# A change to a kernel

A Trainium2 kernel in Tile for eight cores. Each change is traced through the code before it is run; then its result is given, and at the end why.

## The inputs

From the reference program:

~~~python
kernel_name = 'mk_adj_preln_d2_adj_r2_8a7747'
~~~

The reference program's inputs, by name, type and shape, before any split over the cores:

~~~text
x: bfloat16 [1354, 128]
adj: bfloat16 [1354, 1354]
L0_gnn_weight: bfloat16 [128, 128]
L0_gnn_bias: bfloat16 [128]
L1_gnn_Wq: bfloat16 [1024, 128]
L1_gnn_Wk: bfloat16 [1024, 128]
L1_gnn_Wv: bfloat16 [1024, 128]
L1_gnn_Wo: bfloat16 [128, 1024]
~~~

## The kernel

This version passes the check below. Lines that stand in the diff are not repeated here, as marked.

~~~python
import math
import concourse.bass as bass
from concourse import mybir, bass_isa
from concourse.masks import make_identity
BF = mybir.dt.bfloat16
F32 = mybir.dt.float32
AF = mybir.ActivationFunctionType
OP = mybir.AluOpType
AX = mybir.AxisListType
ET = mybir.EngineType
N = 1354
D = 128
H = 8
NT = 11
TAIL = N - 128 * (NT - 1)
HPC = 16
GPC = HPC * N
R = 170
GP = R * 128
QC = 452
AC = 339
ATMAX = 0.5 * math.log(1.996 / 0.004)
SCALE = D ** -0.5
QKLIM = (40.0 / SCALE) ** 2
ADJLIM = 15.0 ** 2
def input_shard_spec():
    return {}
def tsz(t):
    return 128 if t < NT - 1 else TAIL
def kernel(tc, ins, outs):
    nc = tc.nc
    x, adj = ins["x"], ins["adj"]
    W, bias = ins["L0_gnn_weight"], ins["L0_gnn_bias"]
    Wo = ins["L1_gnn_Wo"]
    out = outs[0]
    V_, S_, P_, T_ = nc.vector, nc.scalar, nc.gpsimd, nc.tensor
    pid = nc.sync.partition_id()
    r0 = nc.sync.snap(pid * 169 + (pid // 4), min_val=0, max_val=1184)
    off = nc.sync.snap((pid % 4) * 32, min_val=0, max_val=96)
    import contextlib
    with contextlib.ExitStack() as es:
        cs = es.enter_context(tc.sbuf_pool(name="cs", bufs=1))
        ps = es.enter_context(tc.psum_pool(name="ps", bufs=2))
        dr = es.enter_context(tc.tile_pool(name="dr", bufs=1, space=bass.MemoryType.DRAM))
        es2 = contextlib.ExitStack()
        pr = es2.enter_context(tc.sbuf_pool(name="pr", bufs=1))
        def pS(dtype=F32):
            if dtype is F32:
                return ps.tile([128, 3, 512], F32, name="S", tag="S")
            return ps.tile([128, 3072], BF, name="Sb", tag="S")
        def pA(dtype=F32):
# ... lines 52 to 307 stand in the diff
        x1m = cs.tile([128, 2, D], F32, name="x1m")
        P_.tensor_scalar_mul(x1m[:, 0, :], x1[:, 0, :], mcol[:])
        st2 = cs.tile([128, 2, 6], F32, name="st2")
        mv2 = cs.tile([128, 2, 2], F32, name="mv2")
        h1 = cs.tile([128, 2, D], BF, name="h1")
# ... lines 313 to 321 stand in the diff
        p = pA(BF)
# ... lines 323 to 420 stand in the diff
        def slow_path():
            with tc.For_i(0, HPC, 1) as hd:
# ... lines 423 to 441 stand in the diff
                    for gi in range(3):
                        w_ = QC if gi < 2 else 450
                        T_.matmul(s[0:k, gi, 0:w_], lhsT=qh[:, n * 128:n * 128 + k], rhs=kh[:, gi * QC:gi * QC + w_],
                                  start=True, stop=True)
                    ar = wk.tile([128, 3, QC], BF, name="far", bufs=1)
                    V_.memset(ar[:, 2, 448:452], 0.0)
                    nc.sync.dma_start(out=ar[0:k].rearrange("p a b -> p (a b)")[:, 0:N], in_=adj[n * 128:n * 128 + k, :])
                    sc = wk.tile([128, 3 * QC], F32, name="fsc", bufs=1)
                    for gi in range(3):
                        w_ = QC if gi < 2 else 450
                        V_.scalar_tensor_tensor(sc[0:k, gi * QC:gi * QC + w_], ar[0:k, gi, 0:w_], 2.0 / SCALE,
                                                s[0:k, gi, 0:w_], OP.mult, OP.add)
                    mx = wk.tile([128, 1], F32, name="fmx", bufs=1)
                    V_.reduce_max(mx[0:k], sc[0:k, 0:N], axis=AX.X)
                    V_.tensor_scalar_mul(mx[0:k], mx[0:k], -SCALE)
                    pb = wk.tile([128, N], BF, name="fpb", bufs=1)
                    S_.activation(pb[0:k], sc[0:k, 0:N], AF.Exp, scale=SCALE, bias=mx[0:k])
                    pt_ = wk.tile([128, NT, 128], BF, name="fpt", bufs=1)
                    p = pS(BF)
                    for t in range(NT):
                        m = tsz(t)
                        T_.transpose(p[0:m, t * 128:t * 128 + k], pb[0:k, t * 128:t * 128 + m], ident[0:k, 0:k])
                    for t in range(NT):
                        m = tsz(t)
                        V_.tensor_copy(pt_[0:m, t, 0:k], p[0:m, t * 128:t * 128 + k])
                    a = pS()[:, 0, :]
                    for t in range(NT):
                        m = tsz(t)
                        T_.matmul(a[0:32, 0:k], lhsT=vv[0:m, t, :], rhs=pt_[0:m, t, 0:k], start=(t == 0), stop=(t == NT - 1))
                    ot = wk.tile([9, 128], BF, name="fot", bufs=1)
                    V_.tensor_copy(ot[:, 0:k], a[0:9, 0:k])
                    nc.sync.dma_start(out=dO[9:18, bass.ds(hb + (96 + n * 128), k)], in_=ot[:, 0:k])
        def guard():
            f = nc.values_load(flag[:], min_val=0, max_val=1)
# ... lines 476 to 481 stand in the diff
            n_ = 128 if b == 0 else 42
            fs = nc.sync.value_load(flag[:], min_val=0, max_val=1)
            dv = dO[bass.ds(fs * 9, 9), bass.ds(96 - off, GP)].rearrange("e (r j) -> r e j", j=128)
            oi = wk.tile([128, 9, 128], BF, name=f"oi{b}", bufs=1)
# ... lines 486 to 493 stand in the diff
            rc = wk.tile([128, 128], F32, name=f"rc{b}", bufs=1)
            V_.tensor_scalar_max(rc[:, 0:n_], p[:, 0:n_], 1e-36)
            V_.reciprocal(rc[:, 0:n_], rc[:, 0:n_])
            yield
            p = pA(BF)
            for h in range(H):
                T_.transpose(p[:, h * 128:h * 128 + n_], oi[0:n_, h, :], ident[0:n_, 0:n_])
            oT = wk.tile([128, H, 128], BF, name=f"oT{b}", bufs=1)
            V_.tensor_mul(oT[:, :, 0:n_], p[:].rearrange("p (h r) -> p h r", h=H)[:, :, 0:n_],
                          rc[:, 0:n_].unsqueeze(1).to_broadcast([128, H, n_]))
            yield
            p = pA()
            for h in range(H):
                T_.matmul(p[0:n_, 0:D], lhsT=oT[:, h, 0:n_], rhs=woT[:, h, :], start=(h == 0), stop=(h == H - 1))
            ys = wk.tile([128, D], BF, name=f"ys{b}", bufs=1)
            if b == 1:
                P_.memset(ys[:], 0.0)
            V_.tensor_add(ys[0:n_], p[0:n_, 0:D], x1m[:, 0, :] if b == 0 else x1[0:n_, 1, :])
            ev = wk.tile([128, 8, D], BF, name=f"ev{b}", bufs=1)
            with tc.collective(replica_groups=[list(range(8))], shared_outs=[ev[:]], sems=1) as cc:
                (recv,) = cc.sems
                cc.remote_dma_broadcast_einops(ev[:], ys[:], remote_sem=recv, repeat="R p f -> S p R f")
                cc.wait_inc(recv, 16, acquire=[ev[:]])
            every[b] = ev
            if b == 0:
# ... lines 519 to 537 stand in the diff
        def av(i):
            hd, t = units[i]
            m = tsz(t)
            if t == 0:
                acc[hd] = pA()
# ... lines 543 to 549 stand in the diff
                V_.tensor_copy(ot[:], a[:, 0:AC])
                for c in range(4):
                    ln = AC if c < 3 else N - 3 * AC
# ... lines 553 to 563 stand in the diff
                s = pS()
                for gi in range(3):
                    T_.matmul(s[0:m, gi, 0:QC], lhsT=kT[32 * gi:32 * gi + H, hd, t * 128:t * 128 + m],
                              rhs=qT[32 * gi:32 * gi + H, hd, :], start=True, stop=True, tile_position=(32 * gi, 0))
                pe = wk.tile([128, 3 * QC], BF, name="pe", bufs=3)
                S_.activation(pe[0:m].rearrange("p (a b) -> p a b", b=QC), s[0:m, :, 0:QC], AF.Exp, scale=SCALE)
# ... lines 570 to 579 stand in the diff
                av(i)
        for _ in project(1):
            pass
~~~

## The check

Each version is built for the chip and then run in the instruction-level simulator with its race detector on. The run must end, and the outputs must be finite and agree with the reference within bounds. A version can fail by a data race, a semaphore race, a deadlock, NaN or inf, wrong values, a read of memory that it has not written, or a refusal by the build. The simulator fills memory that was never written with NaN and refuses most reads of bytes that still belong to an earlier tile. Tile gives a tile its slot at its first write; tiles of one tag take their slots in the order in which the code first writes them, while other ready work may be reordered; a deadlock over slots is found when the kernel is built.

## Change 1, to the kernel above

~~~diff
--- before.py
+++ after.py
@@ -52,256 +52,274 @@
             if dtype is F32:
                 return ps.tile([128, 512], F32, name="A", tag="A")
             return ps.tile([128, 1024], BF, name="Ab", tag="A")
-        xs = pr.tile([128, NT, D], BF, name="xs")
-        V_.memset(xs[:, NT - 1, :], 0.0)
-        nc.sync.dma_start(out=xs[:, 0:NT - 1, :], in_=x[0:1280, :].rearrange("(t p) d -> p t d", p=128))
-        nc.sync.dma_start(out=xs[0:TAIL, NT - 1, :], in_=x[1280:N, :])
+        xo = cs.tile([128, 2, D], BF, name="xo")
+        V_.memset(xo[:], 0.0)
         Ws = cs.tile([128, D], BF, name="Ws")
         nc.scalar.dma_start(out=Ws[:], in_=W[:, :])
-        bcol = cs.tile([128, 1], BF, name="bcol")
-        nc.scalar.dma_start(out=bcol[:], in_=bias[:].rearrange("(p o) -> p o", o=1))
         brow = cs.tile([128, D], BF, name="brow")
-        nc.scalar.dma_start(out=brow[:], in_=bias[:].rearrange("(o d) -> o d", o=1).partition_broadcast(128)
-                            if False else bias[:].partition_broadcast(128))
-        xo = cs.tile([128, 2, D], BF, name="xo")
-        V_.memset(xo[:], 0.0)
+        nc.scalar.dma_start(out=brow[:], in_=bias[:].partition_broadcast(128))
+        S_.preload_act_table_set("natural_log_exp_and_others")
+        nc.sync.dma_start(out=xo[:, 0, :], in_=x[bass.ds(r0, 128), :])
+        nc.sync.dma_start(out=xo[0:42, 1, :], in_=x[bass.ds(r0 + 128, 42), :])
         ao = pr.tile([128, 2, N], BF, name="ao")
         nc.sync.dma_start(out=ao[:, 0, :], in_=adj[bass.ds(r0, 128), :])
-        nc.sync.dma_start(out=ao[0:1, 1, :], in_=adj[bass.ds(r0 + 169, 1), :])
-        nc.sync.dma_start(out=ao[1:42, 1, :], in_=adj[bass.ds(r0 + 128, 41), :])
-        nc.sync.dma_start(out=xo[:, 0, :], in_=x[bass.ds(r0, 128), :])
-        nc.sync.dma_start(out=xo[0:1, 1, :], in_=x[bass.ds(r0 + 169, 1), :])
-        nc.sync.dma_start(out=xo[1:42, 1, :], in_=x[bass.ds(r0 + 128, 41), :])
+        nc.sync.dma_start(out=ao[0:42, 1, :], in_=adj[bass.ds(r0 + 128, 42), :])
         ad = pr.tile([128, NT, N], BF, name="ad")
         for k in range(5):
             nc.sync.dma_start(out=ad[:, 2 * k:2 * k + 2, :],
                               in_=adj[256 * k:256 * k + 256, :].rearrange("(t p) m -> p t m", p=128))
         nc.sync.dma_start(out=ad[0:TAIL, NT - 1, :], in_=adj[1280:N, :])
+        ident = cs.tile([128, 128], BF, name="ident")
+        make_identity(nc, ident[:])
+        hp = cs.tile([128, 4], F32, name="hp")
+        P_.memset(hp[:], 0.5)
+        hm = cs.tile([128, 2], F32, name="hm")
+        P_.memset(hm[:], -0.5)
+        xt = cs.tile([128, 2, D + 2], BF, name="xt")
+        P_.memset(xt[:], 0.0)
+        sup = cs.tile([128, 2, D], F32, name="sup")
+        P_.memset(sup[:], 0.0)
         wraw = {}
-        for nm in ("q", "k", "v"):
+        for nm in ("k", "q", "v"):
             w = pr.tile([128, H, D], BF, name="w" + nm)
-            nc.scalar.dma_start(out=w[:], in_=ins["L1_gnn_W" + nm][:, :].rearrange("(j h) d -> j h d", h=H))
+            pat = "(h j) d -> j h d" if nm == "v" else "(j h) d -> j h d"
+            nc.gpsimd.dma_start(out=w[:], in_=ins["L1_gnn_W" + nm][:, :].rearrange(pat, h=H))
             wraw[nm] = w
         wo = cs.tile([128, 128, H], BF, name="wo")
-        nc.scalar.dma_start(out=wo[:], in_=Wo[:, :].rearrange("o (j h) -> o j h", h=H))
-        ident = cs.tile([128, 128], BF, name="ident")
-        make_identity(nc, ident[:])
+        nc.gpsimd.dma_start(out=wo[:], in_=Wo[:, :].rearrange("o (j h) -> o j h", h=H))
         qT = cs.tile([128, HPC, QC], BF, name="qT")
         P_.memset(qT[:, :, 450:452], 0.0)
         kT = cs.tile([128, HPC, N], BF, name="kT")
-        Vt = cs.tile([128, NT, HPC, 32], BF, name="Vt")
-        P_.memset(Vt[:], 0.0)
-        P_.memset(Vt[:, :, :, 8:9], 1.0)
         E = cs.tile([128, NT, 3 * QC], BF, name="E")
         P_.memset(E[:, :, N:], 0.0)
-        fill = cs.tile([18, 128], BF, name="fill")
-        P_.memset(fill[:], 0.0)
         mrow = cs.tile([1, 4], F32, name="mrow")
         P_.memset(mrow[:], 0.0)
         P_.memset(mrow[:, 0:1], 1.0)
+        mcol = cs.tile([128, 1], F32, name="mcol")
+        P_.memset(mcol[:], 1.0)
+        fill = cs.tile([18, 128], BF, name="fill")
+        P_.memset(fill[:], 0.0)
+        bnd = cs.tile([128, 8], F32, name="bnd")
+        P_.memset(bnd[:], 0.0)
+        Vt = cs.tile([128, HPC, NT, 32], BF, name="Vt")
+        P_.memset(Vt[:], 0.0)
+        P_.memset(Vt[:, :, :, 8:9], 1.0)
         dm = dr.tile([4, 1], F32, name="dm")
         nc.gpsimd.dma_start(out=dm[:, :].rearrange("a b -> b a"), in_=mrow[:])
-        mcol = cs.tile([128, 1], F32, name="mcol")
-        P_.memset(mcol[:], 1.0)
-        dq = {nm: dr.tile([H, GP], BF, name="d" + nm) for nm in "qkv"}
+        nc.gpsimd.dma_start(out=mcol[0:1, :], in_=dm[bass.ds(nc.gpsimd.partition_id() % 4, 1), :])
+        dqa = {nm: dr.tile([H, 16384], BF, name="da" + nm) for nm in "qk"}
+        dq = {nm: dr.tile([H, GP], BF, name="d" + nm) for nm in "qk"}
+        dvn = dr.tile([GP, H], BF, name="dvn")
         dO = dr.tile([18, GP + 96], BF, name="dO")
         nc.gpsimd.dma_start(out=dO[:, 0:96], in_=fill[:, 0:96])
         nc.gpsimd.dma_start(out=dO[:, 96 + GPC:GP + 96], in_=fill[:, 0:GP - GPC])
-        nc.sync.dma_start(out=mcol[0:1, :], in_=dm[bass.ds(pid % 4, 1), :])
-        lnb = cs.tile([128, 1], F32, name="lnb")
-        P_.memset(lnb[:], -20.0 * math.log(2.0))
         _c = [0]
-        def col(n=NT):
+        def col(n=2, dt=F32):
             _c[0] += 1
-            return cs.tile([128, n], F32, name=f"c{_c[0]}")
-        st = cs.tile([128, NT, 6], F32, name="st")
-        mv = cs.tile([128, NT, 2], F32, name="mv")
-        for t in range(NT):
-            V_.bn_stats(st[:, t, :], xs[:, t, :])
-            V_.bn_aggr(mv[:, t, :], st[:, t, :])
-        g = pr.tile([128, NT, D], BF, name="g")
-        for t in range(NT):
-            V_.tensor_scalar(g[:, t, :], xs[:, t, :], mv[:, t, 0:1], 0.0, OP.subtract, OP.max)
-        sq = cs.tile([128, NT * 2], F32, name="sq")
-        V_.tensor_scalar_add(sq[:, 0:NT], mv[:, :, 1], 1e-5)
-        gg = pr.tile([128, NT, D], F32, name="gg")
-        V_.tensor_mul(gg[:], g[:], g[:])
-        V_.reduce_sum(sq[:, NT:], gg[:], axis=AX.X)
-        bsq = cs.tile([128, D], F32, name="bsq")
-        bn2 = col(1)
-        V_.tensor_mul(bsq[:], brow[:], brow[:])
-        V_.reduce_sum(bn2[:], bsq[:], axis=AX.X)
-        bnv = col(1)
-        S_.activation(bnv[:], bn2[:], AF.Sqrt)
-        V_.tensor_scalar_max(bnv[:], bnv[:], 1e-15)
-        bth = col(1)
-        S_.activation(bth[:], bnv[:], AF.Tanh)
+            return cs.tile([128, n], dt, name=f"c{_c[0]}")
+        def div(o, a, b):
+            q = col(a.shape[1])
+            V_.reciprocal(q[:], b[:])
+            V_.tensor_mul(o[:], a[:], q[:])
+        man = es.enter_context(tc.manual_schedule(engines={ET.PE, ET.Activation, ET.DVE}))
+        blocks = ((0, 128), (128, R))
+        junk = cs.tile([128, D], F32, name="junk")
+        junk2 = cs.tile([128, D], F32, name="junk2")
+        st = cs.tile([128, 2, 6], F32, name="st")
+        mv = cs.tile([128, 2, 2], F32, name="mv")
+        g = cs.tile([128, 2, D], BF, name="g")
+        for b in range(2):
+            V_.bn_stats(st[:, b, :], xo[:, b, :])
+        for b in range(2):
+            V_.bn_aggr(mv[:, b, :], st[:, b, :])
+        for b in range(2):
+            V_.tensor_scalar(g[:, b, :], xo[:, b, :], mv[:, b, 0:1], 0.0, OP.subtract, OP.max)
+        ve, rve, sg, xn2 = col(), col(), col(), col()
+        V_.tensor_scalar_add(ve[:], mv[:, :, 1], 1e-5)
+        V_.reciprocal(rve[:], ve[:])
+        pW = pA(BF)
+        T_.transpose(pW[:, 0:128], Ws[:], ident[:])
+        pg = pA(BF)
+        for b in range(2):
+            T_.transpose(pg[:, b * 128:b * 128 + 128], g[:, b, :], ident[:])
+        gT = cs.tile([128, 256], BF, name="gT")
+        V_.tensor_copy(gT[:], pg[:, 0:256])
+        WTx = cs.tile([128, D + 1], BF, name="WTx")
+        S_.activation(WTx[:, 0:128], pW[:, 0:128], AF.Copy)
+        bn2, bnv, bt, b0, b1, bth, bf_, y2, y21 = [col(1) for _ in range(9)]
+        V_.scalar_tensor_tensor(junk2[:], brow[:], 1.0, brow[:], OP.mult, OP.mult, accum_out=bn2[:])
+        P_.tensor_tensor(bnv[:], bn2[:], hp[:, 0:1], OP.pow)
+        P_.tensor_scalar_max(bnv[:], bnv[:], 1e-15)
+        r, xn = col(), col()
+        P_.tensor_tensor(r[:], rve[:], hp[:, 0:2], OP.pow)
+        S_.activation(bt[:], bnv[:], AF.Exp, scale=-2.0)
+        V_.tensor_scalar(b0[:], bt[:], -1.0, 1.0, OP.mult, OP.add)
+        V_.tensor_scalar_add(b1[:], bt[:], 1.0)
+        div(bth, b0, b1)
         V_.tensor_scalar_min(bth[:], bth[:], 0.996)
-        bf_ = col(1)
-        V_.reciprocal(bf_[:], bnv[:])
-        V_.tensor_mul(bf_[:], bf_[:], bth[:])
-        y2 = col(1)
+        div(bf_, bth, bnv)
         V_.tensor_mul(y2[:], bth[:], bth[:])
-        hbc = cs.tile([128, 1], BF, name="hbc")
-        V_.tensor_mul(hbc[:], bcol[:], bf_[:])
         hbr = cs.tile([128, D], F32, name="hbr")
         V_.tensor_scalar_mul(hbr[:], brow[:], bf_[:])
-        WTx = cs.tile([128, D + 1], BF, name="WTx")
-        p = pA(BF)
-        T_.transpose(p[:, 0:128], Ws[:], ident[:])
-        V_.tensor_copy(WTx[:, 0:128], p[:, 0:128])
-        p = pA()
-        T_.matmul(p[:, 0:1], lhsT=Ws[:], rhs=hbc[:], start=True, stop=True)
-        V_.tensor_copy(WTx[:, 128:129], p[:, 0:1])
-        gT = pr.tile([128, NT * 128], BF, name="gT")
-        p = pS(BF)
-        for t in range(NT):
-            T_.transpose(p[:, t * 128:t * 128 + 128], g[:, t, :], ident[:])
-        S_.activation(gT[:, 0:704], p[:, 0:704], AF.Copy)
-        V_.tensor_copy(gT[:, 704:], p[:, 704:1408])
-        Gp = [pS(), pS()]
-        def G(t, a, b):
-            return Gp[t // 6][:, (t % 6) // 2, (t % 2) * 160 + a:(t % 2) * 160 + b]
-        for t in range(NT):
-            T_.matmul(G(t, 0, 129), lhsT=gT[:, t * 128:t * 128 + 128], rhs=WTx[:], start=True, stop=True)
+        V_.tensor_scalar_add(y21[:], y2[:], 1.0)
+        zc = col(1)
+        V_.scalar_tensor_tensor(junk2[:], WTx[:, 0:128], 1.0, hbr[:], OP.mult, OP.mult, accum_out=zc[:])
+        V_.tensor_copy(WTx[:, 128:129], zc[:])
+        for b in range(2):
+            S_.activation(junk[:], g[:, b, :], AF.Square, accum_out=sg[:, b:b + 1])
+        Gp = pA()
+        for b in range(2):
+            T_.matmul(Gp[:, 160 * b:160 * b + 129], lhsT=gT[:, b * 128:b * 128 + 128], rhs=WTx[:], start=True, stop=True)
         gq = col()
-        junk = cs.tile([128, D], F32, name="junk")
-        for t in range(NT):
-            S_.activation(junk[:], G(t, 0, 128), AF.Square, accum_out=gq[:, t:t + 1])
-        dh0 = col()
-        for i, (a, b) in enumerate(((0, 6), (6, 11))):
-            n_ = b - a
-            src = Gp[i][:, :, 0:320].rearrange("p a (b c) -> p a b c", c=160)[:, :, :, 128]
-            if n_ == 6:
-                V_.tensor_copy(dh0[:, 0:6].rearrange("p (a b) -> p a b", b=2), src)
+        for b in range(2):
+            S_.activation(junk[:], Gp[:, 160 * b:160 * b + 128], AF.Square, accum_out=gq[:, b:b + 1])
+        V_.tensor_mul(xn2[:], sg[:], rve[:])
+        V_.tensor_scalar_max(xn2[:], xn2[:], 1e-30)
+        P_.tensor_tensor(xn[:], xn2[:], hp[:, 0:2], OP.pow)
+        mxn2, mxn, imx, dh2, k0, ixn = [col() for _ in range(6)]
+        V_.tensor_mul(mxn2[:], gq[:], rve[:])
+        V_.tensor_scalar_max(mxn2[:], mxn2[:], 1e-30)
+        P_.tensor_tensor(mxn[:], mxn2[:], hp[:, 0:2], OP.pow)
+        def artanh2(src, cap):
+            nd, ln, o = col(4), col(4), col()
+            V_.tensor_scalar(nd[:, 0:2], src, cap, 1.0, OP.min, OP.add)
+            V_.tensor_scalar(nd[:, 2:4], src, cap, 1.0, OP.min, OP.subtract)
+            V_.tensor_scalar_mul(nd[:, 2:4], nd[:, 2:4], -1.0)
+            S_.activation(ln[:], nd[:], AF.Ln)
+            V_.tensor_sub(o[:], ln[:, 0:2], ln[:, 2:4])
+            return o
+        at1 = artanh2(xn[:], 0.99999988)
+        div(k0, at1, xn)
+        s2, tt, t1, t0, al, k1 = [col() for _ in range(6)]
+        V_.tensor_mul(s2[:], mxn[:], k0[:])
+        S_.activation(tt[:], s2[:], AF.Exp, scale=-1.0)
+        V_.reciprocal(imx[:], mxn[:])
+        dsrc = Gp[:, 0:320].rearrange("p (b c) -> p b c", c=160)[:, :, 128]
+        V_.scalar_tensor_tensor(dh2[:], dsrc, 2.0, r[:], OP.mult, OP.mult)
+        V_.tensor_mul(k1[:], imx[:], dh2[:])
+        V_.tensor_scalar(t0[:], tt[:], -1.0, 1.0, OP.mult, OP.add)
+        V_.tensor_scalar_add(t1[:], tt[:], 1.0)
+        div(al, t0, t1)
+        V_.tensor_scalar_min(al[:], al[:], 0.996)
+        xy2, x2, Ap, Q, q_, P1, u_, w_, den, rd, rd2, am = [col() for _ in range(12)]
+        V_.tensor_mul(xy2[:], al[:], k1[:])
+        V_.tensor_mul(x2[:], al[:], al[:])
+        V_.tensor_mul(am[:], al[:], imx[:])
+        V_.tensor_scalar_add(Ap[:], xy2[:], y21[:])
+        V_.tensor_scalar(Q[:], x2[:], -1.0, 1.0, OP.mult, OP.add)
+        V_.scalar_tensor_tensor(q_[:], x2[:], y2[:], xy2[:], OP.mult, OP.add)
+        V_.tensor_mul(P1[:], Ap[:], al[:])
+        V_.tensor_mul(u_[:], Ap[:], xy2[:])
+        V_.tensor_scalar(den[:], q_[:], 1.0, 1e-15, OP.add, OP.max)
+        V_.tensor_mul(P1[:], P1[:], P1[:])
+        V_.scalar_tensor_tensor(w_[:], Q[:], y2[:], u_[:], OP.mult, OP.add)
+        V_.reciprocal(rd[:], den[:])
+        V_.tensor_mul(w_[:], w_[:], Q[:])
+        V_.tensor_mul(rd2[:], rd[:], rd[:])
+        h2, hn, ac, bc, ihn, ra = [col() for _ in range(6)]
+        V_.tensor_add(h2[:], P1[:], w_[:])
+        V_.tensor_mul(h2[:], h2[:], rd2[:])
+        V_.tensor_scalar_max(h2[:], h2[:], 1e-30)
+        P_.tensor_tensor(hn[:], h2[:], hp[:, 0:2], OP.pow)
+        V_.tensor_mul(ac[:], Ap[:], am[:])
+        V_.tensor_mul(rd2[:], r[:], rd[:])
+        V_.tensor_mul(ac[:], ac[:], rd2[:])
+        V_.tensor_mul(bc[:], Q[:], rd[:])
+        V_.tensor_scalar_mul(ac[:], ac[:], 0.5)
+        V_.tensor_scalar_mul(bc[:], bc[:], 0.5)
+        at2_ = artanh2(hn[:], 0.996)
+        V_.reciprocal(ihn[:], hn[:])
+        V_.tensor_mul(ra[:], at2_[:], ihn[:])
+        V_.tensor_mul(ac[:], ac[:], ra[:])
+        V_.tensor_mul(xt[:, :, D], bc[:], ra[:])
+        for b, (c0, c1) in enumerate(blocks):
+            V_.tensor_scalar_mul(xt[0:c1 - c0, b, 0:D], Gp[0:c1 - c0, 160 * b:160 * b + 128], ac[0:c1 - c0, b:b + 1])
+        xe = cs.tile([128, 8, 2 * (D + 2)], BF, name="xe")
+        with tc.collective(replica_groups=[list(range(8))], shared_outs=[xe[:]], sems=1) as cc:
+            (recv,) = cc.sems
+            cc.remote_dma_broadcast_einops(xe[:], xt[:].rearrange("p b f -> p (b f)"), remote_sem=recv,
+                                           repeat="R p f -> S p R f")
+            cc.wait_inc(recv, 16, acquire=[xe[:]])
+        aoT = pr.tile([128, 16, R], BF, name="aoT")
+        for b in range(2):
+            p = pS(BF)
+            pv = p[:].rearrange("p (t c) -> p t c", c=256)
+            kk = (128, 42)[b]
+            for c in range(8):
+                m0 = 169 * c + c // 4 + 128 * b
+                T_.transpose(pv[0:kk, c, 0:128], ao[:, 0, m0:m0 + kk], ident[:])
+                T_.transpose(pv[0:kk, c, 128:R], ao[0:42, 1, m0:m0 + kk], ident[0:42, 0:42])
+            if b == 0:
+                S_.activation(aoT[0:kk, 8 * b:8 * b + 8, :], pv[0:kk, 0:8, 0:R], AF.Copy)
             else:
-                V_.tensor_copy(dh0[:, 6:10].rearrange("p (a b) -> p a b", b=2), src[:, 0:2, :])
-                V_.tensor_copy(dh0[:, 10:11], src[:, 2, 0:1])
-        sr = cs.tile([128, NT * 2], F32, name="sr")
-        S_.activation(sr[:], sq[:], AF.Sqrt)
-        gqr = col()
-        S_.activation(gqr[:], gq[:], AF.Sqrt)
-        r = col()
-        V_.reciprocal(r[:], sr[:, 0:NT])
-        xn = col()
-        V_.tensor_mul(xn[:], sr[:, NT:], r[:])
-        V_.tensor_scalar_max(xn[:], xn[:], 1e-15)
-        mxn = col()
-        V_.tensor_mul(mxn[:], gqr[:], r[:])
-        V_.tensor_scalar_max(mxn[:], mxn[:], 1e-15)
-        imx = col()
-        V_.reciprocal(imx[:], mxn[:])
-        dh = col()
-        V_.tensor_mul(dh[:], dh0[:], r[:])
-        xc = col()
-        V_.tensor_scalar_min(xc[:], xn[:], 0.99999988)
-        def artanh2(dst, src):
-            dn, nu = col(), col()
-            V_.tensor_scalar(dn[:], src, -1.0, 1.0, OP.mult, OP.add)
-            V_.reciprocal(dn[:], dn[:])
-            V_.scalar_tensor_tensor(nu[:], src, 1.0, dn[:], OP.add, OP.mult)
-            S_.activation(dst, nu[:], AF.Ln)
-        at2 = col()
-        artanh2(at2[:], xc[:])
-        ixn = col()
-        V_.reciprocal(ixn[:], xn[:])
-        s2 = col()
-        V_.tensor_mul(s2[:], mxn[:], ixn[:])
-        V_.tensor_mul(s2[:], s2[:], at2[:])
-        tt = col()
-        S_.activation(tt[:], s2[:], AF.Exp, scale=-1.0)
-        t1, al = col(), col()
-        V_.tensor_scalar_add(t1[:], tt[:], 1.0)
-        V_.reciprocal(t1[:], t1[:])
-        V_.tensor_scalar(al[:], tt[:], -1.0, 1.0, OP.mult, OP.add)
-        V_.tensor_mul(al[:], al[:], t1[:])
-        V_.tensor_scalar_min(al[:], al[:], 0.996)
-        am, xy, x2, den, A, B = [col() for _ in range(6)]
-        V_.tensor_mul(am[:], al[:], imx[:])
-        V_.tensor_mul(xy[:], am[:], dh[:])
-        V_.tensor_mul(x2[:], al[:], al[:])
-        e1 = col()
-        V_.tensor_scalar(e1[:], xy[:], 2.0, 1.0, OP.mult, OP.add)
-        V_.scalar_tensor_tensor(den[:], x2[:], y2[:], e1[:], OP.mult, OP.add)
-        V_.tensor_scalar_max(den[:], den[:], 1e-15)
-        V_.reciprocal(den[:], den[:])
-        V_.scalar_tensor_tensor(A[:], e1[:], y2[:], am[:], OP.add, OP.mult)
-        V_.tensor_mul(A[:], A[:], den[:])
-        V_.tensor_scalar(B[:], x2[:], -1.0, 1.0, OP.mult, OP.add)
-        V_.tensor_mul(B[:], B[:], den[:])
-        w1, w2, w3 = col(), col(), col()
-        V_.tensor_mul(w1[:], A[:], mxn[:])
-        V_.tensor_mul(w1[:], w1[:], w1[:])
-        V_.tensor_mul(w2[:], A[:], dh[:])
-        V_.tensor_mul(w3[:], B[:], y2[:].to_broadcast([128, NT]))
-        V_.scalar_tensor_tensor(w3[:], w2[:], 2.0, w3[:], OP.mult, OP.add)
-        V_.tensor_mul(w3[:], w3[:], B[:])
-        V_.tensor_add(w1[:], w1[:], w3[:])
-        V_.tensor_scalar_max(w1[:], w1[:], 1e-30)
-        hn = col()
-        S_.activation(hn[:], w1[:], AF.Ln, scale=float(2.0 ** 40))
-        S_.activation(hn[:], hn[:], AF.Exp, scale=0.5, bias=lnb[:])
-        hc, at, ra = col(), col(), col()
-        V_.tensor_scalar_min(hc[:], hn[:], 0.996)
-        artanh2(at[:], hc[:])
-        V_.reciprocal(ra[:], hn[:])
-        V_.scalar_tensor_tensor(ra[:], at[:], 0.5, ra[:], OP.mult, OP.mult)
-        ac = col()
-        V_.tensor_mul(ac[:], A[:], r[:])
-        V_.tensor_mul(ac[:], ac[:], ra[:])
-        xt = pr.tile([128, NT, D + 1], BF, name="xt")
-        V_.tensor_mul(xt[:, :, D], B[:], ra[:])
-        for t in range(NT):
-            if t % 2:
-                S_.activation(xt[:, t, 0:D], G(t, 0, 128), AF.Copy, scale=ac[:, t:t + 1])
-            else:
-                V_.tensor_scalar_mul(xt[:, t, 0:D], G(t, 0, 128), ac[:, t:t + 1])
-        aoT = pr.tile([128, NT, R], BF, name="aoT")
-        p = pS(BF)
-        pv = p[:].rearrange("p (t c) -> p t c", c=256)
-        for t in range(NT):
+                V_.tensor_copy(aoT[0:kk, 8 * b:8 * b + 8, :], pv[0:kk, 0:8, 0:R])
+        wT = {}
+        def flip(nm):
+            w = pr.tile([128, H * 128], BF, name="wT" + nm)
+            p = pA(BF)
+            for h in range(H):
+                T_.transpose(p[:, h * 128:h * 128 + 128], wraw[nm][:, h, :], ident[:])
+            V_.tensor_copy(w[:], p[:])
+            wT[nm] = w
+        def e_step(t):
             m = tsz(t)
-            T_.transpose(pv[0:m, t, 0:128], ao[:, 0, t * 128:t * 128 + m], ident[:])
-            T_.transpose(pv[0:m, t, 128:R], ao[0:42, 1, t * 128:t * 128 + m], ident[0:42, 0:42])
-        V_.tensor_copy(aoT[:, 0:10, :], pv[:, 0:10, 0:R])
-        V_.tensor_copy(aoT[0:TAIL, 10, :], pv[0:TAIL, 10, 0:R])
-        sp = pS()
-        for b, (c0, c1) in enumerate(((0, 128), (128, R))):
-            for t in range(NT):
-                m = tsz(t)
-                T_.matmul(sp[0:c1 - c0, b, 0:D + 1], lhsT=aoT[0:m, t, c0:c1], rhs=xt[0:m, t, :],
-                          start=(t == 0), stop=(t == NT - 1))
-        sup = cs.tile([128, 2, D], F32, name="sup")
-        P_.memset(sup[:], 0.0)
+            p = pS(BF)
+            for n in range(NT):
+                k = tsz(n)
+                T_.transpose(p[0:m, n * 128:n * 128 + k], ad[0:k, n, t * 128:t * 128 + m], ident[0:k, 0:k])
+            S_.activation(E[0:m, t, 0:N], p[0:m, 0:N], AF.Exp, scale=2.0)
+        for nm in "kqv":
+            flip(nm)
+        e_step(0)
+        e_step(1)
+        e_step(2)
+        pd = pA()
+        def d_step(t):
+            m = tsz(t)
+            for n in range(NT):
+                k = tsz(n)
+                T_.matmul(pd[0:m, 0:m], lhsT=ad[0:k, n, t * 128:t * 128 + m], rhs=ad[0:k, n, t * 128:t * 128 + m],
+                          start=(t == 0 and n == 0), stop=(t == NT - 1 and n == NT - 1), skip_group_check=True)
+        sp = pA()
+        xv = xe[:].rearrange("p c (b f) -> p c b f", b=2)
+        for b, (c0, c1) in enumerate(blocks):
+            i_ = 0
+            for bb in range(2):
+                for c in range(8):
+                    kk = 128 if bb == 0 else (42 if c in (3, 7) else 41)
+                    T_.matmul(sp[0:c1 - c0, 160 * b:160 * b + D + 1], lhsT=aoT[0:kk, 8 * bb + c, c0:c1],
+                              rhs=xv[0:kk, c, bb, 0:D + 1], start=(i_ == 0), stop=(i_ == 15))
+                    i_ += 1
+        spc = col()
         for b, n_ in ((0, 128), (1, 42)):
-            V_.scalar_tensor_tensor(sup[0:n_, b, :], hbr[0:n_, :], sp[0:n_, b, D:D + 1], sp[0:n_, b, 0:D],
+            V_.tensor_copy(spc[0:n_, b:b + 1], sp[0:n_, 160 * b + D:160 * b + D + 1])
+        for b, n_ in ((0, 128), (1, 42)):
+            V_.scalar_tensor_tensor(sup[0:n_, b, :], hbr[0:n_, :], spc[0:n_, b:b + 1], sp[0:n_, 160 * b:160 * b + D],
                                     OP.mult, OP.add)
-        s4 = col(4)
+        s4, n4 = col(4), col(4)
         for b in range(2):
             S_.activation(junk[:], sup[:, b, :], AF.Square, accum_out=s4[:, b:b + 1])
         rsu = cs.tile([128, 2, D], F32, name="rsu")
+        for b in range(2):
+            V_.scalar_tensor_tensor(junk2[:], sup[:, b, :], 0.0, sup[:, b, :], OP.max, OP.mult, accum_out=s4[:, 2 + b:3 + b])
         V_.tensor_scalar_max(rsu[:], sup[:], 0.0)
-        rs2 = cs.tile([128, 2, D], F32, name="rs2")
-        V_.tensor_mul(rs2[:], rsu[:], rsu[:])
-        V_.reduce_sum(s4[:, 2:4], rs2[:], axis=AX.X)
-        n4 = col(4)
-        hp = cs.tile([128, 4], F32, name="hp")
-        P_.memset(hp[:, 0:2], 0.5)
-        P_.memset(hp[:, 2:4], 0.5)
-        hm = cs.tile([128, 2], F32, name="hm")
-        P_.memset(hm[:], -0.5)
-        P_.tensor_scalar_max(n4[:], s4[:], 1e-30)
-        P_.tensor_tensor(n4[:], n4[:], hp[:], OP.pow)
-        f2, n2, c2, tq = col(2), col(2), col(2), col(2)
-        i4 = col(4)
-        V_.reciprocal(i4[:, 0:2], n4[:, 0:2])
-        V_.scalar_tensor_tensor(f2[:], n4[:, 0:2], ATMAX, i4[:, 0:2], OP.min, OP.mult)
+        V_.tensor_scalar_max(s4[:], s4[:], 1e-30)
+        P_.tensor_tensor(n4[:], s4[:], hp[:], OP.pow)
+        e_step(3)
+        for t in range(5):
+            d_step(t)
+        f2, n2, c2, tq, u0, u1, i4 = [col() for _ in range(7)]
+        V_.reciprocal(i4[:], n4[:, 0:2])
+        V_.scalar_tensor_tensor(f2[:], n4[:, 0:2], ATMAX, i4[:], OP.min, OP.mult)
         V_.tensor_mul(n2[:], f2[:], n4[:, 2:4])
         V_.tensor_scalar_max(n2[:], n2[:], 1e-15)
-        S_.activation(tq[:], n2[:], AF.Tanh)
+        S_.activation(tq[:], n2[:], AF.Exp, scale=-2.0)
         V_.reciprocal(c2[:], n2[:])
-        V_.scalar_tensor_tensor(c2[:], tq[:], 0.996, c2[:], OP.min, OP.mult)
         V_.tensor_mul(c2[:], c2[:], f2[:])
+        V_.tensor_scalar(u0[:], tq[:], -1.0, 1.0, OP.mult, OP.add)
+        V_.tensor_scalar_add(u1[:], tq[:], 1.0)
+        div(u0, u0, u1)
+        V_.scalar_tensor_tensor(c2[:], u0[:], 0.996, c2[:], OP.min, OP.mult)
         x1 = cs.tile([128, 2, D], F32, name="x1")
         for b in range(2):
             V_.scalar_tensor_tensor(x1[:, b, :], rsu[:, b, :], c2[:, b:b + 1], xo[:, b, :], OP.mult, OP.add)
@@ -313,9 +331,11 @@
         rst = col(2)
         for b in range(2):
             V_.bn_stats(st2[:, b, :], x1[:, b, :])
+        for b in range(2):
             V_.bn_aggr(mv2[:, b, :], st2[:, b, :])
         P_.tensor_scalar_add(rst[:], mv2[:, :, 1], 1e-5)
         P_.tensor_tensor(rst[:], rst[:], hm[:], OP.pow)
+        e_step(4)
         for b in range(2):
             V_.tensor_scalar(h1[:, b, :], x1[:, b, :], mv2[:, b, 0:1], rst[:, b:b + 1], OP.subtract, OP.mult)
         h1T = cs.tile([128, R], BF, name="h1T")
@@ -323,98 +343,91 @@
         T_.transpose(p[:, 0:128], h1[:, 0, :], ident[:])
         T_.transpose(p[:, 128:R], h1[0:42, 1, :], ident[0:42, 0:42])
         V_.tensor_scalar_max(h1T[:], p[:, 0:R], 0.0)
-        wT = {}
-        for nm in "qkv":
-            w = pr.tile([128, H * 128], BF, name="wT" + nm)
+        gsq = []
+        def qkv(nm, b, on_act):
+            c0, c1 = blocks[b]
+            n_ = c1 - c0
+            p = pS()
+            for hf in range(2):
+                T_.matmul(p[0:n_, hf, :], lhsT=h1T[:, c0:c1], rhs=wT[nm][:, hf * 512:hf * 512 + 512],
+                          start=True, stop=True)
+            sb = pr.tile([128, H, 128], BF, name="qkvsb", bufs=6)
+            src = p[0:n_, 0:2, :].rearrange("p a b -> p (a b)")
+            dst = sb[0:n_, :, :].rearrange("p a b -> p (a b)")
+            if on_act:
+                S_.activation(dst, src, AF.Copy)
+            else:
+                V_.tensor_copy(dst, src)
+            if nm == "v":
+                nc.sync.dma_start(out=dvn[c0 * 128:c1 * 128, :].rearrange("(r j) h -> r (j h)", j=128), in_=dst)
+                return
+            if b == 0:
+                nc.sync.dma_start(out=dqa[nm][:, :].rearrange("h (r j) -> r h j", j=128), in_=sb[:])
+            nc.gpsimd.dma_start(out=dq[nm][:, :].rearrange("h (r j) -> r h j", j=128)[c0:c1], in_=sb[0:n_])
+            sqt = cs.tile([128, H, 128], BF, name="sqt", bufs=4)
+            P_.tensor_mul(sqt[0:n_], sb[0:n_], sb[0:n_])
+            gsq.append((n_, sqt))
+        def load_heads(d0, d1):
+            src = dqa if d1 <= 12 else dq
+            n_ = d1 - d0
+            hv = {nm: src[nm][:, bass.ds(off + d0 * N, n_ * N)].rearrange("h (D n) -> h D n", n=N) for nm in "qk"}
+            for gi in range(3):
+                nc.sync.dma_start(out=kT[32 * gi:32 * gi + H, d0:d1, :], in_=hv["k"])
+            for gi in range(3):
+                w_ = QC if gi < 2 else 450
+                nc.sync.dma_start(out=qT[32 * gi:32 * gi + H, d0:d1, 0:w_], in_=hv["q"][:, :, gi * QC:gi * QC + w_])
+        def load_v(hd):
+            for t0_, n_ in ((0, 1280), (1280, TAIL)):
+                src = dvn[bass.ds(off + (hd * N + t0_), n_), :]
+                if t0_ == 0:
+                    nc.sync.dma_start(out=Vt[:, hd, 0:10, 0:H], in_=src.rearrange("(t m) h -> m t h", m=128))
+                else:
+                    nc.sync.dma_start(out=Vt[0:TAIL, hd, 10, 0:H], in_=src)
+        qkv("k", 0, True)
+        qkv("q", 0, False)
+        load_heads(0, 2)
+        qkv("v", 0, True)
+        qkv("v", 1, False)
+        load_v(0)
+        e_step(5)
+        qkv("k", 1, False)
+        e_step(6)
+        qkv("q", 1, False)
+        load_heads(2, 12)
+        for t in range(7, NT):
+            e_step(t)
+        for t in range(5, NT):
+            d_step(t)
+        dg = cs.tile([128, 128], F32, name="dg")
+        V_.tensor_mul(dg[:], pd[:, 0:128], ident[:])
+        V_.reduce_sum(bnd[:, 4:5], dg[:], axis=AX.X)
+        load_v(1)
+        load_heads(12, 16)
+        woT = cs.tile([128, H, D], BF, name="woT")
+        def flip_wo():
             p = pA(BF)
             for h in range(H):
-                T_.transpose(p[:, h * 128:h * 128 + 128], wraw[nm][:, h, :], ident[:])
-            V_.tensor_copy(w[:], p[:])
-            wT[nm] = w
-        woT = cs.tile([128, H, D], BF, name="woT")
-        p = pA(BF)
-        for h in range(H):
-            T_.transpose(p[:, h * 128:h * 128 + 128], wo[:, :, h], ident[:])
-        V_.tensor_copy(woT[:].rearrange("p a b -> p (a b)"), p[:])
-        i_ = 0
-        gsq = []
-        for nm in "kqv":
-            for b, (c0, c1) in enumerate(((0, 128), (128, R))):
-                n_ = c1 - c0
-                p = pS()
-                for hf in range(2):
-                    T_.matmul(p[0:n_, hf, :], lhsT=h1T[:, c0:c1], rhs=wT[nm][:, hf * 512:hf * 512 + 512],
-                              start=True, stop=True)
-                sb = pr.tile([128, H, 128], BF, name="qkvsb", bufs=6)
-                src = p[0:n_, 0:2, :].rearrange("p a b -> p (a b)")
-                dst = sb[0:n_, :, :].rearrange("p a b -> p (a b)")
-                if i_ % 2 == 0:
-                    S_.activation(dst, src, AF.Copy)
-                else:
-                    V_.tensor_copy(dst, src)
-                i_ += 1
-                if nm != "v":
-                    sqt = pr.tile([128, H, 128], BF, name="sqt", bufs=2)
-                    P_.tensor_mul(sqt[0:n_], sb[0:n_], sb[0:n_])
-                    gsq.append((nm, n_, sqt))
-                dv = dq[nm][:, :].rearrange("h (r j) -> r h j", j=128)
-                if b == 0:
-                    nc.sync.dma_start(out=dv[0:128], in_=sb[:])
-                else:
-                    nc.sync.dma_start(out=dv[169:170], in_=sb[0:1])
-                    nc.sync.dma_start(out=dv[128:169], in_=sb[1:42])
-        for t in range(NT):
-            m = tsz(t)
-            p = pS(BF)
-            for n in range(NT):
-                k = tsz(n)
-                T_.transpose(p[0:m, n * 128:n * 128 + k], ad[0:k, n, t * 128:t * 128 + m], ident[0:k, 0:k])
-            S_.activation(E[0:m, t, 0:N], p[0:m, 0:N], AF.Exp, scale=2.0)
-        bnd = cs.tile([128, 8], F32, name="bnd")
-        P_.memset(bnd[:], 0.0)
-        for i, (nm, n_, sqt) in enumerate(gsq):
+                T_.transpose(p[:, h * 128:h * 128 + 128], wo[:, :, h], ident[:])
+            V_.tensor_copy(woT[:].rearrange("p a b -> p (a b)"), p[:])
+        flag = cs.tile([1, 1], mybir.dt.int32, name="flag")
+        def bound_qk(i):
+            n_, sqt = gsq[i]
             p = pA()
             for h in range(H):
                 T_.matmul(p[0:n_, 0:128], lhsT=ident[0:n_, 0:n_], rhs=sqt[0:n_, h, :], start=(h == 0), stop=(h == H - 1))
             V_.reduce_max(bnd[0:n_, i:i + 1], p[0:n_, 0:128], axis=AX.X)
-        p = pA()
-        for t in range(NT):
-            m = tsz(t)
-            for n in range(NT):
-                k = tsz(n)
-                T_.matmul(p[0:m, 0:m], lhsT=ad[0:k, n, t * 128:t * 128 + m], rhs=ad[0:k, n, t * 128:t * 128 + m],
-                          start=(t == 0 and n == 0), stop=(t == NT - 1 and n == NT - 1), skip_group_check=True)
-        dg = cs.tile([128, 128], F32, name="dg")
-        V_.tensor_mul(dg[:], p[:, 0:128], ident[:])
-        V_.reduce_sum(bnd[:, 4:5], dg[:], axis=AX.X)
-        bal = cs.tile([128, 8], F32, name="bal")
-        P_.partition_all_reduce(bal[:], bnd[:], channels=128, reduce_op=bass_isa.ReduceOp.max)
-        b3 = cs.tile([1, 4], F32, name="b3")
-        flag = cs.tile([1, 1], mybir.dt.int32, name="flag")
-        V_.tensor_tensor(b3[:, 0:1], bal[0:1, 0:1], bal[0:1, 1:2], OP.max)
-        V_.tensor_tensor(b3[:, 1:2], bal[0:1, 2:3], bal[0:1, 3:4], OP.max)
-        V_.tensor_mul(b3[:, 0:1], b3[:, 0:1], b3[:, 1:2])
-        V_.tensor_single_scalar(b3[:, 0:1], b3[:, 0:1], QKLIM, OP.is_ge)
-        V_.tensor_single_scalar(b3[:, 1:2], bal[0:1, 4:5], ADJLIM, OP.is_ge)
-        V_.tensor_tensor(flag[:], b3[:, 0:1], b3[:, 1:2], OP.max)
-        def heads(nm):
-            return dq[nm][:, bass.ds(off, GPC)].rearrange("h (D n) -> h D n", n=N)
-        for (d0, d1) in ((0, 4), (4, 16)):
-            for gi in range(3):
-                nc.sync.dma_start(out=kT[32 * gi:32 * gi + H, d0:d1, :], in_=heads("k")[:, d0:d1, :])
-                w_ = QC if gi < 2 else 450
-                nc.sync.dma_start(out=qT[32 * gi:32 * gi + H, d0:d1, 0:w_],
-                                  in_=heads("q")[:, d0:d1, gi * QC:gi * QC + w_])
-        vT = pr.tile([128, N], BF, name="vT")
-        for h in range(H):
-            nc.sync.dma_start(out=vT[16 * h:16 * h + 16, :], in_=heads("v")[h, :, :])
-        p = pS(BF)
-        for t in range(NT):
-            m = tsz(t)
-            T_.transpose(p[0:m, t * 128:t * 128 + 128], vT[:, t * 128:t * 128 + m], ident[:])
-        pv = p[:, 0:NT * 128].rearrange("p (t h e) -> p t e h", t=NT, e=HPC)
-        V_.tensor_copy(Vt[:, 0:10, :, 0:H], pv[:, 0:10])
-        V_.tensor_copy(Vt[0:TAIL, 10, :, 0:H], pv[0:TAIL, 10])
+        def bound_flag():
+            bal = cs.tile([128, 8], F32, name="bal")
+            P_.partition_all_reduce(bal[:], bnd[:], channels=128, reduce_op=bass_isa.ReduceOp.max)
+            yield
+            b3 = cs.tile([1, 4], F32, name="b3")
+            V_.tensor_tensor(b3[:, 0:1], bal[0:1, 0:1], bal[0:1, 2:3], OP.max)
+            V_.tensor_tensor(b3[:, 1:2], bal[0:1, 1:2], bal[0:1, 3:4], OP.max)
+            V_.tensor_mul(b3[:, 0:1], b3[:, 0:1], b3[:, 1:2])
+            V_.tensor_single_scalar(b3[:, 0:1], b3[:, 0:1], QKLIM, OP.is_ge)
+            V_.tensor_single_scalar(b3[:, 1:2], bal[0:1, 4:5], ADJLIM, OP.is_ge)
+            V_.tensor_tensor(flag[:], b3[:, 0:1], b3[:, 1:2], OP.max)
+            yield
         es2.close()
         wk = es.enter_context(tc.sbuf_pool(name="wk", bufs=3, reuse_waits="tile"))
         fl = {}
@@ -423,19 +436,13 @@
                 hb = hd * N
                 qh = wk.tile([H, N], BF, name="fq", bufs=1)
                 kh = wk.tile([H, N], BF, name="fk", bufs=1)
-                vh = wk.tile([H, N], BF, name="fv", bufs=1)
-                for t_, nm in ((qh, "q"), (kh, "k"), (vh, "v")):
+                for t_, nm in ((qh, "q"), (kh, "k")):
                     nc.sync.dma_start(out=t_[:], in_=dq[nm][:, bass.ds(off + hb, N)])
                 vv = wk.tile([128, NT, 32], BF, name="fvv", bufs=1)
                 V_.memset(vv[:], 0.0)
                 V_.memset(vv[:, :, 8:9], 1.0)
-                p = pS(BF)
-                for t in range(NT):
-                    m = tsz(t)
-                    T_.transpose(p[0:m, 8 * t:8 * t + 8], vh[:, t * 128:t * 128 + m], ident[0:H, 0:H])
-                for t in range(NT):
-                    m = tsz(t)
-                    V_.tensor_copy(vv[0:m, t, 0:8], p[0:m, 8 * t:8 * t + 8])
+                nc.sync.dma_start(out=vv[:, 0:10, 0:H], in_=dvn[bass.ds(off + hb, 1280), :].rearrange("(t m) h -> m t h", m=128))
+                nc.sync.dma_start(out=vv[0:TAIL, 10, 0:H], in_=dvn[bass.ds(off + hb + 1280, TAIL), :])
                 for n in range(NT):
                     k = tsz(n)
                     s = pS()
@@ -476,6 +483,8 @@
             with tc.If(f > 0):
                 slow_path()
         every = {}
+        badd = wk.tile([64, 8, D], BF, name="badd", bufs=1)
+        P_.memset(badd[:], 0.0)
         base = [out[0:676, :].rearrange("(c r) d -> r c d", r=169),
                 out[677:1353, :].rearrange("(c r) d -> r c d", r=169)]
         def project(b):
@@ -486,8 +495,7 @@
             if b == 0:
                 nc.sync.dma_start(out=oi[:], in_=dv[0:128])
             else:
-                nc.sync.dma_start(out=oi[0:1], in_=dv[169:170])
-                nc.sync.dma_start(out=oi[1:42], in_=dv[128:169])
+                nc.sync.dma_start(out=oi[0:42], in_=dv[128:170])
             yield
             p = pA(BF)
             T_.transpose(p[:, 0:n_], oi[0:n_, 8, :], ident[0:n_, 0:n_])
@@ -519,19 +527,15 @@
                 for hf in range(2):
                     nc.sync.dma_start(out=base[hf][1:128], in_=ev[1:128, 4 * hf:4 * hf + 4, :])
                     nc.sync.dma_start(out=base[hf][0:1, 0:1], in_=ev[0:1, 4 * hf:4 * hf + 1, :])
+                    nc.gpsimd.dma_start(out=badd[41:42, 4 * hf:4 * hf + 3, :], in_=ev[0:1, 4 * hf + 1:4 * hf + 4, :])
             else:
-                nc.sync.dma_start(out=base[0][128:169], in_=ev[1:42, 0:4, :])
-                nc.scalar.dma_start(out=base[1][128:169], in_=ev[1:42, 4:8, :])
-                bd = wk.tile([1, 8, D], BF, name="bd", bufs=1)
-                V_.tensor_copy(bd[:], ev[0:1, :, :])
-                V_.tensor_add(bd[:, 0:3, :], ev[0:1, 0:3, :], every[0][0:1, 1:4, :])
-                V_.tensor_add(bd[:, 4:7, :], ev[0:1, 4:7, :], every[0][0:1, 5:8, :])
+                o1 = wk.tile([42, 8, D], BF, name="o1", bufs=1)
+                V_.tensor_add(o1[:], ev[0:42], badd[0:42])
                 for hf, eng in ((0, nc.sync), (1, nc.scalar)):
-                    b0 = 169 + 677 * hf
-                    eng.dma_start(out=out[b0 - 169:b0 + 508, :].rearrange("(c r) d -> r c d", r=169)[0:1, 1:4]
-                                  if False else out[b0:b0 + 3 * 169, :].rearrange("(c r) d -> r c d", r=169)[0:1],
-                                  in_=bd[:, 4 * hf:4 * hf + 3, :])
-                    eng.dma_start(out=out[b0 + 507:b0 + 508, :], in_=bd[:, 4 * hf + 3, :])
+                    b0 = 128 + 677 * hf
+                    eng.dma_start(out=out[b0:b0 + 3 * 169, :].rearrange("(c r) d -> r c d", r=169)[0:42],
+                                  in_=o1[:, 4 * hf:4 * hf + 3, :])
+                    eng.dma_start(out=out[b0 + 507:b0 + 549, :], in_=o1[:, 4 * hf + 3, :])
             yield
         units = [(hd, t) for hd in range(HPC) for t in range(NT)]
         ptile, acc = {}, {}
@@ -543,7 +547,7 @@
             a = acc[hd]
             pt = ptile.pop(i)
             for c in range(4):
-                T_.matmul(a[32 * c:32 * c + 32, 0:AC], lhsT=Vt[0:m, t, hd, :], rhs=pt[0:m, AC * c:AC * c + AC],
+                T_.matmul(a[32 * c:32 * c + 32, 0:AC], lhsT=Vt[0:m, hd, t, :], rhs=pt[0:m, AC * c:AC * c + AC],
                           start=(t == 0), stop=(t == NT - 1), skip_group_check=True, tile_position=(0, 32 * c))
             if t == NT - 1:
                 ot = wk.tile([128, AC], BF, name="ot", bufs=3)
@@ -553,11 +557,12 @@
                     i0 = 96 + N * hd + AC * c
                     (nc.sync, nc.gpsimd)[c % 2].dma_start(out=dO[0:9, i0:i0 + ln], in_=ot[32 * c:32 * c + 9, 0:ln])
                 acc.pop(hd)
-        with tc.manual_schedule(engines={ET.PE, ET.Activation, ET.DVE}):
+        if True:
             LAG = 2
             g0 = project(0)
             step = lambda: next(g0)
             nop = lambda: None
+            bf = bound_flag()
             pj = [step, nop, nop, nop, step, nop, step, nop, step]
             for i, (hd, t) in enumerate(units):
                 m = tsz(t)
@@ -570,10 +575,18 @@
                 pt = wk.tile([128, 3 * QC], BF, name="pt", bufs=4)
                 V_.tensor_mul(pt[0:m], pe[0:m], E[0:m, t, :])
                 ptile[i] = pt
+                if t == 0 and hd + 2 < HPC:
+                    load_v(hd + 2)
+                if t == 3 and hd < 4:
+                    bound_qk(hd)
+                if t == 3 and hd in (4, 5):
+                    next(bf)
+                if t == 3 and hd == 6:
+                    guard()
+                if t == 3 and hd == 8:
+                    flip_wo()
                 if i >= LAG:
                     av(i - LAG)
-                if i == 3 * NT:
-                    guard()
                 if i >= 14 * NT + 4 and pj:
                     pj.pop(0)()
             for i in range(len(units) - LAG, len(units)):
~~~

### Trace

1. The hunks in order.
- Front end: `xs`, `bcol` and the 11-tile LayerNorm become a two-block computation on `xo` [128,2,D]. Block 1 now holds rows r0+128..r0+169 in order.
- `xt` [128,2,130] is broadcast to `xe` [128,8,260]. `aoT` becomes [128,16,R]. `manual_schedule` now opens early.
- PSUM: `pW`, `pg`, `Gp`, flips, `pd`, `sp` use tag A (2 slots of one bank); `aoT` and `e_step` use tag S (2 slots of three).
- qkv: `dqa`, `dvn`, `load_heads`, `load_v`, and `Vt` as [128,HPC,NT,32].
- Bounds become `bound_qk`, `bound_flag`; `guard` moves to hd 6; `flip_wo` to hd 8.
- Slow path loads `vv` from `dvn`. `project` uses rows 128..169; output uses `badd`, `o1`.

2. Row indices. r0 = 169c + c//4, so c=0 gives 0, c=4 gives 677, c=7 gives 1184. `x[bass.ds(r0 + 128, 42), :]` ends at 1354 for c=7, exactly N. Partition 41 of block 1 is row 169, which previously sat at partition 0. Its users change with it, among them `ao[0:42, 1, :]`, the `dq` slice `[c0:c1]`, and `oi[0:42]` from `dv[128:170]`.

3. Does unwritten data enter the statistics? `V_.memset(xo[:], 0.0)` covers block-1 rows 42..127. There g=0 and sg=0; `tensor_scalar_max(xn2[:], xn2[:], 1e-30)` gives xn=1e-15; both logarithms see 1, so k0=0, tt=1, al=0, den=1. `h2` is floored too. All stays finite. For real rows the cap 0.99999988 leaves 1.2e-7 as the smaller Ln argument, which is positive.

4. Algebra. tanh(s) is (1-e)/(1+e) with e=exp(-2s); `s2` already carries the doubled artanh, so scale -1 is right. `xy2` is 2x·y, `Ap` is 1+2xy+y², `Q` is 1-x², and the squared norm is (Ap·al)² + Q(Q·y2 + Ap·xy2), which is what `P1`, `w_` and `rd2` form. `rd2` is overwritten only after `h2` consumed it, and Tile orders that WAR. `zc[d]` sums W[o,d]·hb[o] from `WTx` and `hbr`, equal to the removed `Ws`/`hbc` matmul. `ac` and `bc` take the 0.5 because `artanh2` returns twice artanh. These agree with the removed expressions.

5. Operand legality. The `pow` calls are Pool on SBUF operands. `scalar_tensor_tensor` with `dsrc` has one PSUM tensor; `sup` takes the scalar from `spc` and one PSUM input. All start at partition 0. `preload_act_table_set` is a call whose rules the Trainium skill does not say; nothing printed reads from it.

6. Are two groups open in one bank at once? `Gp` has two single matmuls with `start=True` at columns 0..128 and 160..288. The second clears bits, not data, as the Trainium skill's PSUM page says, and nothing accumulates afterwards. `sp` runs 16 matmuls for b=0 to completion, then 16 for b=1 at column 160; b=0's data survives. `pd` accumulates from t=0,n=0 to t=10,n=10 alone in its bank.

7. Tag A order of first writes: pW, pg, Gp, flips k,q,v, sp, pd, the h1T tile. `pd = pA()` precedes `sp = pA()`, but slots go by first write, so sp is first. Flip q needs Gp free: its last reader is the `xt` scaling, earlier on DVE. The h1T tile needs sp's slot, whose last reader is `sup`, before `x1`. pd keeps the other slot until `dg`. The next A tile comes after `dg`. No cycle.

8. Main loop, LAG 2. At hd, t=2 `av` opens acc[hd]; acc[hd-1] ended at t=1. At t=3 `bound_qk(hd)` takes the second slot and its reduce frees it. `flip_wo` at hd 8 is alike. `project(0)` steps at i=158,162,164,166; acc[14] lives from i=156 to 166, one slot, and each stage's tile is read by DVE before the next. `guard` at hd 6 uses only tag S in its body; unit i's `s` was already read by its Exp.

9. Broadcast. `xt` is memset in full, so all 260 columns are defined. `xe` in `cs` is never reused. `wait_inc(recv, 16, acquire=[xe[:]])` has the same form as the `ev` one, with its own collective and semaphore. The read of xe covers kk = 41, or 42 for c=3,7: 4·169+1=677 rows per half, each once. `aoT` slices start at m0=169c+c//4+128b, ending at 1354 for c=7.

10. v layout. The "(h j)" pattern with flip gives output columns in natural order o. The `dvn` row is r·128+j and column h with o=8j+h, equal to the older "(j h)" split. The greatest row is 96+15·1354+1354=21760=GP, in bounds. `Vt[:, hd, 0:10, 0:H]` receives [128,10,8]. `load_v(0)` comes after both v stores, and Tile carries the DRAM dependency; heads hd+2 load two heads ahead. The slow path's loads follow its memsets on the same tile.

11. `dqa` has 16384 columns; heads to 12 need 96+16248=16344, and block 0 writes all 16384. Heads 12..15 read `dq`, filled by both blocks. `gsq` order is k0,q0,k1,q1, matching max(0,2) and max(1,3) in `bound_flag`. Its two steps at hd 4 and 5 precede `guard` at hd 6, and the four bounds end at hd 3.

12. Lifetimes: after `es2.close()`, `sqt`, `wo`, `xe`, `Vt` and `ident` are in `cs`; the remaining `pr` tiles have no later reader. Space: cs about 129 KB (kT 43328, E 29832, qT 14464, Vt 11264, sqt 8192, the rest small) plus pr 65 KB (ad 29788, qkvsb 12288, wraw and wT 12288, ao and aoT 10856), some 194 KB against 208 KiB.

13. Output. `badd` is zeroed and row 41, slots 0..2 and 4..6, gets row 0 of cores 1..3 and 5..7. `o1` rows go to 128+677hf+169c+(0..41). Row 41 is the next core's row 0, written nowhere else, since `base[hf][0:1, 0:1]` writes only c=0. The last core's slice is 42 rows, b0+507..b0+549, ending at 677 and 1354. `mcol` masks the duplicate residual at row 0 only, so row 41 counts once.

14. No fault found. The riskiest access is the `xe` gather feeding `sp`, closed by `acquire=[xe[:]]`; next is the tag-A order of `pd` and `sp`, closed by allocation at first write. Residual doubt lies in wrapping the wider code in `manual_schedule` and in the table preload call. The forecast is a pass.

Verdict before the run: it passes the check (chance of passing: 77 in 100).

### Result

The version passed the check.

## Why change 1 passed

A near version deadlocked:

~~~text
concourse.bass_interp.DeadlockException: Deadlock detected!
Tile S_859 (needed by I-860, InstMatmult from kernel.py::567) is waiting for a slot of tag 'S' (without tag= or offset=, a tile's tag is its name) of pool 'ps' (bufs=2); all of that tag's slots are held by S_841, S_851.
If the tiles on a line above must be live at the same time, raise bufs= for their tag or give some of them another tag.
Core 0, ins I-835, BassTilePoolBoundary (release boundary of pool pr) from kernel.py::427 deadlocked waiting for instruction I-881, InstMatmult from kernel.py::413 to complete in instruction I-835
[cut]
~~~

From that version to this one:

~~~diff
--- before.py
+++ after.py
@@ -118,4 +118,8 @@
             _c[0] += 1
             return cs.tile([128, n], dt, name=f"c{_c[0]}")
+        def div(o, a, b):
+            q = col(a.shape[1])
+            V_.reciprocal(q[:], b[:])
+            V_.tensor_mul(o[:], a[:], q[:])
         man = es.enter_context(tc.manual_schedule(engines={ET.PE, ET.Activation, ET.DVE}))
         blocks = ((0, 128), (128, R))
@@ -152,7 +156,7 @@
         V_.tensor_scalar(b0[:], bt[:], -1.0, 1.0, OP.mult, OP.add)
         V_.tensor_scalar_add(b1[:], bt[:], 1.0)
-        V_.tensor_tensor(bth[:], b0[:], b1[:], OP.divide)
+        div(bth, b0, b1)
         V_.tensor_scalar_min(bth[:], bth[:], 0.996)
-        V_.tensor_tensor(bf_[:], bth[:], bnv[:], OP.divide)
+        div(bf_, bth, bnv)
         V_.tensor_mul(y2[:], bth[:], bth[:])
         hbr = cs.tile([128, D], F32, name="hbr")
@@ -186,5 +190,5 @@
             return o
         at1 = artanh2(xn[:], 0.99999988)
-        V_.tensor_tensor(k0[:], at1[:], xn[:], OP.divide)
+        div(k0, at1, xn)
         s2, tt, t1, t0, al, k1 = [col() for _ in range(6)]
         V_.tensor_mul(s2[:], mxn[:], k0[:])
@@ -196,5 +200,5 @@
         V_.tensor_scalar(t0[:], tt[:], -1.0, 1.0, OP.mult, OP.add)
         V_.tensor_scalar_add(t1[:], tt[:], 1.0)
-        V_.tensor_tensor(al[:], t0[:], t1[:], OP.divide)
+        div(al, t0, t1)
         V_.tensor_scalar_min(al[:], al[:], 0.996)
         xy2, x2, Ap, Q, q_, P1, u_, w_, den, rd, rd2, am = [col() for _ in range(12)]
@@ -315,5 +319,5 @@
         V_.tensor_scalar(u0[:], tq[:], -1.0, 1.0, OP.mult, OP.add)
         V_.tensor_scalar_add(u1[:], tq[:], 1.0)
-        V_.tensor_tensor(u0[:], u0[:], u1[:], OP.divide)
+        div(u0, u0, u1)
         V_.scalar_tensor_tensor(c2[:], u0[:], 0.996, c2[:], OP.min, OP.mult)
         x1 = cs.tile([128, 2, D], F32, name="x1")
@@ -361,5 +365,5 @@
                 nc.sync.dma_start(out=dqa[nm][:, :].rearrange("h (r j) -> r h j", j=128), in_=sb[:])
             nc.gpsimd.dma_start(out=dq[nm][:, :].rearrange("h (r j) -> r h j", j=128)[c0:c1], in_=sb[0:n_])
-            sqt = pr.tile([128, H, 128], BF, name="sqt", bufs=4)
+            sqt = cs.tile([128, H, 128], BF, name="sqt", bufs=4)
             P_.tensor_mul(sqt[0:n_], sb[0:n_], sb[0:n_])
             gsq.append((n_, sqt))
~~~

The likeliest break was the pool boundary at `es2.close()`. `wk` reuses `pr`'s space, so the boundary must wait for the last reader of every `pr` tile. `bound_qk` reads `sqt` from the main loop, after that boundary, at `if t == 3 and hd < 4`. The passing version takes `sqt` from `cs`, which stays open, so no matmul of `bound_qk` holds up `pr`'s release.

The near version had `sqt = pr.tile(...)`. Its message says I-835, "release boundary of pool pr", waits for I-881 at the `bound_qk` matmul, and that S_859 has no slot because S_841 and S_851 hold both. The rest is read from the code, and is likely: units 0 and 1 hold the slots until their Exp writes `pe`, a `wk` tile behind the boundary. `manual_schedule` keeps PE in code order, so unit 2's matmul I-860 stands before I-881, which belongs to unit 3. That closes the cycle. The other lines of the diff replace `OP.divide` by `div`, whose extra tiles are columns of `cs`; they touch neither `pr`, tag S nor an instruction that the message names.

The rule comes from the message and the code: a pool's release may not wait for an instruction ordered behind work that needs the released space. In the kernel before the change the bound matmuls, reading `sqt` from `pr`, stood ahead of `es2.close()`.

On a chip. No chip run of this version is shown, and a pass in the simulator leaves that open.

The trace in hindsight. Step 12 decided it: `sqt` is in `cs` and "the remaining `pr` tiles have no later reader", so the boundary has nothing late to wait for. It stated that as a lifetime fact and did not follow the boundary's wait through PE order and the S slots; step 8 took `bound_qk` only through tag A. Recounted: project steps fall at i = 158, 162, 164, 166; heads to 12 need 96 + 16248 = 16344 of 16384; `dvn` ends at 21760. Step 12's total for `cs` is an estimate. The pass settles, for the simulator, step 14's doubts about the wider `manual_schedule` and step 5's about the table preload.

To carry over. When readers of a pool's tile are moved past that pool's close into a manually ordered loop, check that the close does not wait for an instruction queued behind work needing the freed space; such a tile belongs in a pool that stays open.
